# A change to a kernel

A Trainium2 kernel in raw Bass. Each change is traced through the code before it is run; then its result is given, and at the end why.

## The inputs

From the reference program:

~~~python
kernel_name = 'mk_gnn_resnorm_d4_gnn_r8_4d13f4'
~~~

The reference program's inputs, by name, type and shape:

~~~text
x: float32 [6250, 128]
src: int32 [100000]
dst: int32 [100000]
edge_attr_128: float32 [100000, 128]
edge_type_4: int32 [100000]
L0_gnn_W: float32 [4, 128, 128]
L0_gnn_att_vectors: float32 [5, 4, 64]
L0_gnn_confounder_probs: float32 [5]
L0_gnn_edge_importance: float32 [4]
L0_gnn_bias: float32 [128]
L1_gnn_Ws: float32 [3, 128, 128]
L1_gnn_Wd: float32 [3, 128, 128]
L1_gnn_att_s: float32 [3, 4, 32]
L1_gnn_att_d: float32 [3, 4, 32]
L1_gnn_b: float32 [3, 128]
L2_gnn_u: float32 [1, 64]
L2_gnn_w1a: float32 [256, 256]
L2_gnn_b1a: float32 [256]
L2_gnn_w1b: float32 [256, 256]
L2_gnn_b1b: float32 [256]
L2_gnn_w1c: float32 [256, 256]
L2_gnn_b1c: float32 [256]
L2_gnn_w2a: float32 [384, 256]
L2_gnn_b2a: float32 [256]
L2_gnn_w2b: float32 [256, 128]
L2_gnn_b2b: float32 [128]
L3_gnn_weight: float32 [128, 128]
~~~

## The kernel

This version passes the check below. Parts that the changes do not touch are left out, as marked.

~~~python
import concourse.bass as bass
from concourse import mybir
from contextlib import ExitStack
P = 128
N, E, D = 6250, 100000, 128
NT = -(-N // P)
NTP = NT + 1
NPAD = NTP * P
EC = -(-E // (28 * P)) * 28
EPAD = EC * P
H, C, K5, T4 = 4, 32, 5, 4
S = 4
B = 4
U = 2 * B
WIN = 32
IPC = WIN // S
# ... lines 17 to 23 stand in the diff
CL = 60
# ... lines 25 to 27 left out
REC = 20
# ... lines 29 to 33 left out
HID = 256
W2 = 2 * A0
OWN = D + T4 * H * K5
def gnn(nc, xT, src, dst, windows, edge_windows, W0, W0T, attI, attJ, probs, importance, bias0,
        Ws, WsT, Wd, WdT, attS, attD, bias1, w1a, b1a, w1b, b1b, w1c, b1c, w2a, b2a, w2b, b2b,
        w3T, out):
    fp32, bf16, i32, u32, u16 = (mybir.dt.float32, mybir.dt.bfloat16, mybir.dt.int32, mybir.dt.uint32,
                                     mybir.dt.uint16)
    ALU, ACT, AX = mybir.AluOpType, mybir.ActivationFunctionType, mybir.AxisListType
    ds = bass.ds
    V, A, PE, G = nc.vector, nc.scalar, nc.tensor, nc.gpsimd
# ... lines 45 to 51 left out
    tab1_d = [dram(f"table_layer1_{i}", [NPAD, A1], fp32) for i in range(3)]
# ... lines 53 to 56 left out
    with top:
        def sb(name, shape, dt=fp32, ctx=top):
            return ctx.enter_context(nc.sbuf_tensor(name, shape, dt))
        def pb(name, shape, dt=fp32, ctx=top):
            return ctx.enter_context(nc.psum_tensor(name, shape, dt))
        live = []
        def sem(name):
            live.append(nc.alloc_semaphore(name=name))
            return live[-1]
# ... lines 66 to 69 left out
        def bc(ap, axis, n):
            v = ap.unsqueeze(axis)
            shape = list(v.shape)
            shape[axis] = n
            return v.to_broadcast(shape)
        def flat(ap):
            return ap.rearrange("p a c -> p (a c)")
        xr = sb("xr", [P, NTP, D])
        ident = sb("ident", [P, P])
        identb = sb("identb", [P, P], bf16)
        nid = sb("nid", [P, NTP], i32)
# ... lines 81 to 86 stand in the diff
        strict = sb("strict", [P, P])
# ... lines 88 to 92 left out
        bias = sb("bias", [P, 4, D])
        with ExitStack() as ph:
# ... lines 95 to 105 left out
            CB = QG * IPC
            pool1 = sb("pool1", [P, 2 * 2 * CB * REC + 2 * 2 * (CB + IPC) * REC + 2 * QG * 2 * WIN], fp32, ph)
            pool2 = sb("pool2", [P, NTP * OWN], fp32, ph)
            behind, at = carve(pool1, 0, [CL, NT])
            of_cls, at = carve(pool1, at, [CL, NT])
            up_to, at = carve(pool1, at, [CL, NT])
            val, at1 = carve(pool1, at, [NT, 3, NT])
# ... lines 113 to 120 stand in the diff
                for half in range(2):
                    c, at = carve(pool1, at, [CB, REC], i32)
                    cbuf[v].append(c)
            fbuf = []
            for v in range(2):
                fbuf.append([])
                for half in range(2):
                    c, at = carve(pool1, at, [CB + IPC, REC], i32)
                    fbuf[v].append(c)
            we = []
# ... lines 131 to 147 stand in the diff
            oneH = [sb(f"oneH{i}", [P, NT, STEP], bf16, ph) for i in range(2)]
            ones = sb("ones", [P, P], fp32, ph)
            zerob = sb("zerob", [P, P], bf16, ph)
            upto = sb("upto", [P, P], fp32, ph)
            nrev = sb("nrev", [P, NT], fp32, ph)
# ... lines 153 to 158 left out
            strictb = sb("strictb", [P, P], bf16, ph)
# ... lines 160 to 167 stand in the diff
            dmax = sb("dmax", [NT, 1], fp32, ph)
            cnti = sb("cnti", [NT, 2], i32, ph)
# ... lines 170 to 190 left out
            totals = sb("totals", [1, 2], fp32, ph)
            tripi = sb("tripi", [1, 2], i32, ph)
# ... lines 193 to 199 left out
            aJ = sb("aJ", [P, H * K5], fp32, ph)
# ... lines 201 to 207 stand in the diff
                stage.append(c)
                c, at = carve(flat(xr[:, :, :]), at, [OWN])
                stageN.append(c)
            histp = pb("histp", [P, 512], fp32, ph)
            misc = pb("misc", [P, 512], fp32, ph)
            cnt = [pb(f"cnt{w}", [P, 512], fp32, ph) for w in range(2)]
# ... lines 214 to 220 stand in the diff
            wp = sem("score_weights_done")
            w_ok = sem("score_weights_copied")
# ... lines 223 to 230 left out
            hist_done = sem("hist_done")
# ... lines 232 to 250 left out
            rec_out = sem("records_stored")
# ... lines 252 to 258 stand in the diff
            blank = sem("buffers_blank")
            ex = sem("probs_exp_ready")
            own0_out = sem("own_parts_stored")
            xr_ok = sem("own_rows_copied")
            NCONST = 20
            r0 = flat(rhs0[:, :, :])
            block = ph.enter_context(nc.Block())
            def rounds_of(eng):
# ... lines 267 to 275 stand in the diff
                                (bias[:, 1:4, :], bias1.partition_broadcast(P)),
# ... lines 277 to 291 stand in the diff
                        to = sp.value_load(base_q[v][0:1, 0:1], min_val=0, max_val=GMAX - CB)
# ... lines 293 to 298 stand in the diff
                for half, d in enumerate((rec_d, rec0_d)):
                    sp.dma_start(d[:, ds(end, PADI), :], padr[half][:, :, :]).then_inc(rec_out, 16)
                sp.wait_ge(xr_ok, 1)
                sp.dma_start(own0_d, xown[:, :, D:OWN]).then_inc(own0_out, 16)
# ... lines 303 to 308 left out
            def _(pool):
# ... lines 310 to 360 left out
                for j in range(NT):
                    G.indirect_dma_start(out=xown[:, j, :], out_offset=None, in_=node0_d,
                                         in_offset=bass.IndirectOffsetOnAxis(
# ... lines 364 to 390 stand in the diff
                dve.wait_ge(hist_done, 1)
                V.tensor_copy(degIn[:, :], histp[:, 0:NT])
                dve.drain()
                V.tensor_scalar(rsn[:, :], degIn[:, :], float(CL - 1), -1.0, ALU.min, ALU.mult).then_inc(degs, 1)
# ... lines 395 to 437 left out
                last.then_inc(ranks, 1)
                dve.wait_ge(ordered, 1)
                V.tensor_copy(infos[:, :, :], misc[:, 0:2 * NT].rearrange("p (w j) -> p w j", w=2)).then_inc(info_ok, 1)
                V.tensor_copy(nid[:, 0:NT], misc[:, 2 * NT:3 * NT])
# ... lines 442 to 447 stand in the diff
# ... lines 448 to 464 left out
# ... lines 465 to 471 stand in the diff
                V.tensor_scalar(late[:, 0:1], starts[:, 1:2], float(WIN), None, ALU.mult)
# ... lines 473 to 475 left out
                V.drain().then_inc(trips_ok, 1)
# ... lines 477 to 563 left out
                with dve.Fori(0, n) as i:
                    records(i, 0)
                    choose(i + 1, nxt, True)
# ... lines 567 to 573 stand in the diff
# ... lines 574 to 576 left out
# ... lines 577 to 600 stand in the diff
                    at = slice(j * P, (j + 1) * P)
                    for q, (bank, cols, op) in enumerate(((tabp[0], W2, r0[:, 0:W2]), (tabp[1], W2, r0[:, W2:2 * W2]),
                                                          (ownp, OWN, rhsN[:, :]))):
# ... lines 604 to 615 stand in the diff
                for c in counted:
# ... lines 617 to 623 left out
                for l in range(3):
# ... lines 625 to 636 stand in the diff
                PE.matmul(misc[:, NT:2 * NT], ones[:, :], degIn[:, :], start=True, stop=True).then_inc(prefix, 1)
                pe.wait_ge(cls_ok, 1)
                for q in range(CL // CLS):
                    if q:
                        pe.wait_ge(cls_use, q)
# ... lines 642 to 648 stand in the diff
                    last = PE.matmul(misc[:, 0:3 * NT], one_lo[:, j, :], val[:, j, :, :].rearrange("p w j -> p (w j)"),
                                     start=(j == 0), stop=(j == NT - 1))
                last.then_inc(ordered, 1)
# ... lines 652 to 657 left out
                PE.matmul(misc[:, 2:4], ones[0:NT, :], cntf[:, :], start=True, stop=True).then_inc(ends_ps, 1)
                def select(i):
                    pe.wait_ge(sel_ok, i + 1)
                    for w in range(5):
                        last = PE.matmul(misc[:, w * 2 * QG:(w + 1) * 2 * QG], sel_l[:, w, :], oneq[:, :],
# ... lines 663 to 682 stand in the diff
                v = wps[:, 0:160].rearrange("p (t w) -> p t w", t=T4)
                A.activation(rhs0[:, :, D:A0], v[:, :, 0:20], ACT.Copy)
# ... lines 685 to 691 stand in the diff
                                                          (tabp[1], W2, stage[j % STG][:, W2:2 * W2]),
# ... lines 693 to 701 stand in the diff
                        for q in range(QG):
                            r = act.value_load(place_q[v][0:1, q:q + 1], min_val=0, max_val=CB)
                            for half in range(2):
                                last = A.activation(
                                    fbuf[v][half][:, ds(r, IPC), :].rearrange("p u w -> p (u w)").bitcast(u16),
                                    cbuf[v][half][:, q * IPC:(q + 1) * IPC, :].rearrange("p u w -> p (u w)").bitcast(u16),
# ... lines 708 to 713 stand in the diff
            return eng.value_load(trips[0:1, 0:1], min_val=1, max_val=GMAX // U - 3)
        fresh_semaphores()
        h = sb("h", [P, NTP, D])
        def node_table(tag, frm, rhs, pieces, stage, table, source=None):
            with ExitStack() as ph:
# ... lines 719 to 776 left out
                def _(pool):
# ... lines 778 to 782 left out
                    for j in range(NTP):
                        pool.wait_ge(staged, j + 2)
                        G.indirect_dma_start(out=table, out_offset=bass.IndirectOffsetOnAxis(
# ... lines 786 to 792 stand in the diff
            with ExitStack() as ph:
# ... lines 794 to 809 left out
                PROD = (0, 1, 2, 1)
                prod = [*prod, sb(f"prod_{tag}", [P, S, T * D], fp32, ph)]
                carry = [sb(f"carry_{tag}{u}", [P, T * D], fp32, ph) for u in range(2)]
                sums = [[pb(f"sums_{tag}{b}{u}", [P, 512], fp32, ph) for u in range(B)] for b in range(2)]
                rec_in = [sem(f"rec_in_{tag}{b}") for b in range(2)]
                own_in = [sem(f"own_in_{tag}{b}") for b in range(2)]
                rec_read = [sem(f"rec_read_by_vector_{tag}{b}") for b in range(2)]
# ... lines 817 to 823 left out
                summed = sem(f"products_summed_{tag}")
                carried = sem(f"sum_before_shrunk_{tag}")
                z_ok = sem(f"exponential_sums_ready_{tag}")
# ... lines 827 to 832 stand in the diff
                @block.sync
                def _(sp):
                    def fetch(i, b):
# ... lines 836 to 847 left out
                        for u in range(B):
# ... lines 849 to 854 stand in the diff
                            sp.dma_start(sum_d[s][0:NPAD, :].rearrange("(r p) c -> p r c", p=P),
                                         bc(blank, 1, NTP)).then_inc(zeroed, 16)
# ... lines 857 to 865 left out
                def _(pool):
                    def gather(i, b):
                        pool.wait_ge(rec_in[b], (i + 1) * 16 * NREC)
                        for u in range(B):
                            pool.wait_ge(prods, (i * 2 + b) * B + u + 1)
                            pool.sem_inc(gate_p, 1)
                            for s in range(S):
                                at = (idx[b][:, u, s:s + 1] if T > 1 else
                                      rec[b][:, u, R_SRC + s:R_SRC + s + 1]).bitcast(u32)
# ... lines 875 to 880 stand in the diff
# ... lines 881 to 884 left out
                def _(act):
# ... lines 886 to 901 left out
                    with act.Fori(0, n) as i:
                        for b in range(2):
# ... lines 904 to 911 left out
                            for u in range(B):
                                act.wait_ge(carried, k * B + u + 1)
                                act.wait_ge(kept, k * B + u + 2 * B)
                                keep(js[u], run_z[b][:, :, u], sums[b][u - 1] if u else sums[1 - b][B - 1])
                    j = act.value_load(tile[1][0:1, B:B + 1], min_val=0, max_val=NT)
                    act.wait_ge(summed, n * U + 4)
                    act.wait_ge(kept, n * U + 2 * B)
# ... lines 919 to 937 stand in the diff
# ... lines 938 to 1013 left out
                    def weights(k, b):
# ... lines 1015 to 1024 left out
                        V.tensor_tensor_scan(run_z[b][:, :, :].rearrange("p l u -> p (l u)"),
                                             shrink[b][:, 0, :, :].rearrange("p l u -> p (l u)"),
                                             item_z[:, :, :].rearrange("p l u -> p (l u)"), 0.0, ALU.mult, ALU.add
# ... lines 1028 to 1033 stand in the diff
                    n = turns(dve)
# ... lines 1035 to 1040 left out
                    dve.drain()
# ... lines 1042 to 1050 stand in the diff
                            weights(k, b)
# ... lines 1052 to 1059 left out
                            weigh(k, b, 3)
# ... lines 1061 to 1066 stand in the diff
            def vector(dve):
# ... lines 1068 to 1087 left out
        with ExitStack() as att:
            SUMS0 = NTP * T4 * H * (C + 1)
            ROOM0 = NTP * T4 * A0
            big = sb("big", [P, max(ROOM0, SUMS0 + U * S * A0)], fp32, att)
# ... lines 1092 to 1102 left out
            def scratch(T):
                hf = flat(h[:, :, :])
                n = S * T * D
                prod = [hf[:, v * n:(v + 1) * n].rearrange("p (s w) -> p s w", s=S) for v in range(2)]
                zt = hf[:, 2 * n:2 * n + B * S * T4 * H * K5].rearrange(
                    "p (u s w) -> p u s w", u=B, s=S) if T > 1 else None
                return prod, zt
# ... lines 1110 to 1140 left out
                def _(act):
                    ln_s(act)
# ... lines 1143 to 1146 left out
            for b in range(2):
                v, at = room(at, B, S, A1)
# ... lines 1149 to 1164 stand in the diff
                        V.tensor_scalar(s1, a[:, :, :, C], 1e-16, None, ALU.add)
# ... lines 1166 to 1176 left out
                        else:
# ... lines 1178 to 1183 stand in the diff
                            ln_s(act)
# ... lines 1185 to 1200 left out
                def _(sp):
                    for to, frm in ((w1[:, :, :], w1a), (w2[:, :, :], w1b), (w3[:, :, :], w1c), (w4[:, :, :], w2a),
                                    (w5[:, :, :], w2b), (ba[:, :], b1a), (bb[:, :], b1b),
                                    (bcr[:, :], b1c.partition_broadcast(P)), (b4[:, :], b2a.partition_broadcast(P)),
                                    (b5[:, :], b2b.partition_broadcast(P))):
                        sp.dma_start(to, frm).then_inc(wm_in, 16)
                    sp.wait_ge(wm_in, 160)
# ... lines 1208 to 1361 left out
                    def join(i, u):
                        g = i * U + u
                        for f in range(2):
                            dve.wait_ge(lin1, g * 2 + f + 1)
                            V.tensor_tensor(h0[f][:, :], h0[f][:, :], ps1[f][:, :], ALU.add).then_inc(both1, 1)
                        dve.wait_ge(rec_in[u], (i + 1) * 16)
                        dve.wait_ge(lin2, g * 2 + 2)
                        V.tensor_copy(off[u % 2][:, :], rec[u][:, R_ANY:R_ANY + S].bitcast(fp32)).then_inc(masks, 1)
# ... lines 1370 to 1517 left out
                def _(dve):
                    V.tensor_tensor(xr[:, :, :], xr[:, :, :], bc(b5[:, :], 1, NTP), ALU.add)
                    dve.drain()
                    ln_v(dve)
                @block.scalar
                def _(act):
                    ln_s(act)
        fresh_semaphores()
        with ExitStack() as ph:
# ... lines 1527 to 1537 left out
            blank = sb("blank", [P, D], fp32, ph)
# ... lines 1539 to 1561 left out
                def _(sp):
                    sp.dma_start(w3[:, :], w3T).then_inc(w_in, 16)
                    sp.wait_ge(w_in, 16)
# ... lines 1565 to 1576 left out
                def _(dve):
                    V.memset(blank[:, :], 0.0).then_inc(blank_ok, 1)
                    V.tensor_scalar(iso[:, :], degO[:, :], 1.0, None, ALU.max).then_inc(deg_ok, 1)
                    V.tensor_scalar(spare[:, :], place[:, :], float(NT * P), None, ALU.add)
                    dve.wait_ge(root, 1)
                    V.reciprocal(iso[:, :], iso[:, :])
                    dve.drain()
                    V.tensor_tensor(h[:, :, :], xr[:, :, :], bc(iso[:, :], 2, D), ALU.mult)
                @block.scalar
                def _(act):
                    act.wait_ge(deg_ok, 1)
                    A.activation(iso[:, :], iso[:, :], ACT.Sqrt).then_inc(root, 1)
            with nc.Block() as block:
                @block.sync
                def _(sp):
                    n = turns(sp)
                    with sp.Fori(0, n) as i:
                        for u in range(U):
                            sp.wait_ge(used, i * U + u + 1)
                            sp.dma_start(rec[u][:, :], rec_d[:, ds(i * U + u, 1), :]
                                         .rearrange("p a w -> p (a w)")).then_inc(rec_in[u], 16)
# ... lines 1598 to 1618 left out
                def _(act):
                    act.sem_inc(msg_ok, 2)
                    n = turns(act)
                    with act.Fori(0, n) as i:
                        for u in range(U):
                            g, v = i * U + u, u % 2
                            act.wait_ge(msg_ps, g + 3)
                            act.wait_ge(passed, g * S + 2 * S)
                            A.activation(flat(msg[u][:, :, :]), psM[v][:, :], ACT.Copy).then_inc(msg_ok, 1)
# ... lines 1628 to 1677 left out
            with ExitStack() as fi:
# ... lines 1679 to 1714 left out
                    def _(act):
                        A.activation(ison[:, :], degOn[:, :], ACT.Sqrt).then_inc(mroot, 1)
# ... lines 1717 to 1758 left out
                    def _(dve):
                        dve.sem_inc(relud, 1)
                        def body(i, vs):
                            for v in vs:
                                dve.wait_ge(mult, i * 2 + v + 2)
                                x_ = flat(xn[:, ds(i * 2 + v, 1), :])
                                V.scalar_tensor_tensor(x_, pm[v][:, 0:D], 0.0, x_, ALU.max, ALU.add).then_inc(relud, 1)
                        per_tile(dve, body)
                ln_v, ln_s = normalised(xn[:, :, :], sq, mean[:, :], var[:, :], "L3")
                with nc.Block() as block:
                    @block.vector
                    def _(dve):
                        ln_v(dve)
                        V.drain().then_inc(out_ok, 1)
                    @block.scalar
                    def _(act):
                        ln_s(act)
                    @block.sync
                    def _(sp):
                        sp.wait_ge(out_ok, 1)
                        full = N // P
                        sp.dma_start(out[0:full * P, :].rearrange("(j p) c -> p j c", p=P),
                                     xn[:, 0:full, :]).then_inc(out_out, 16)
                        sp.dma_start(out[full * P:N, :], xn[0:N - full * P, full, :]).then_inc(out_out, 16)
                        sp.wait_ge(out_out, 32)
def lay_out(inputs):
    import numpy as np
    g = {k: np.asarray(v) for k, v in inputs.items()}
# ... lines 1787 to 1794 stand in the diff
    arrays["edge_windows"] = np.stack([a[k:k + E + 1] for k in range(S)], axis=1).reshape(E + 1, S * D)
    W0 = g["L0_gnn_W"]
# ... lines 1797 to 1799 left out
    for name, part in (("attI", att[:, :, :C]), ("attJ", att[:, :, C:])):
# ... lines 1801 to 1803 left out
        arrays[name] = a.reshape(D, H * K5)
# ... lines 1805 to 1808 left out
        arrays[name] = g["L1_gnn_" + name].transpose(1, 0, 2)
        arrays[name + "T"] = g["L1_gnn_" + name].transpose(2, 0, 1)
    for name, part in (("attS", g["L1_gnn_att_s"]), ("attD", g["L1_gnn_att_d"])):
# ... lines 1812 to 1814 left out
        arrays[name] = a.reshape(D, 3, H)
# ... lines 1816 to 1827 left out
    arrays = {f"in_{k}": np.ascontiguousarray(v) for k, v in arrays.items()}
# ... lines 1829 to 1834 left out
    arrays, _ = lay_out(inputs)
# ... lines 1836 to 1841 left out
~~~

## The check

Each version is built for the chip and then run in the instruction-level simulator with its race detector on. The run must end, and the outputs must be finite and agree with the reference within bounds. A version can fail by a data race, a semaphore race, a deadlock, NaN or inf, wrong values, a read of memory that it has not written, or a refusal by the build. The simulator fills memory that was never written with NaN and refuses most reads of bytes that still belong to an earlier tile.

## Change 1, to the kernel above

~~~diff
--- before.py
+++ after.py
@@ -17,7 +17,10 @@
 QG = 13
 STEP = 14
 STEPS = EC // (2 * STEP)
-EARLY, MIDDLE = 0, 20
+EARLY, MIDDLE = 12, 28
+HSTEP = 16
+HTURNS = 25
+EC2 = HTURNS * 2 * HSTEP
 STG = 4
 PADI = 2 * U + U
 RMAX = 160
@@ -81,6 +84,9 @@
         degI = sb("degI", [P, NTP])
         degO = sb("degO", [P, NTP])
         degOn = sb("degOn", [P, NT])
+        alone = sb("alone", [P, NT])
+        rlo = sb("rlo", [P, NT], bf16)
+        rhi = sb("rhi", [P, NT], bf16)
         trips = sb("trips", [1, 1], i32)
         iotaT = sb("iotaT", [P, T4])
         place = sb("place", [P, 1])
@@ -113,8 +119,6 @@
             one_lo, at = carve(pool1, 0, [NT, P])
             one_hi, at = carve(pool1, at, [NT, NT])
             assert at <= 3 * CL * NT
-            one_lo2, at = carve(pool1, 0, [NT, P])
-            one_hi2, at = carve(pool1, at, [NT, NT])
             cbuf, at = [], 0
             for v in range(2):
                 cbuf.append([])
@@ -131,17 +135,15 @@
             for v in range(2):
                 c, at = carve(pool1, at, [QG, 2 * WIN], i32)
                 we.append(c)
-            e32, part, at = [], [], 0
-            for w in range(2):
-                c, at = carve(pool2, at, [EC], i32)
-                e32.append(c)
+            part = []
+            e32, at = carve(pool2, 0, [EC], i32)
             for q in range(2):
                 c, at = carve(pool2, at, [EC], i32)
                 part.append(c)
             xTs, at = carve(pool2, at, [NT * P])
             xown, _ = carve(pool2, 0, [NTP, OWN])
-            lo = [sb(f"lo_{w}", [P, EC], bf16, ph) for w in "ds"]
-            hi = [sb(f"hi_{w}", [P, EC], bf16, ph) for w in "ds"]
+            lo = sb("lo_d", [P, EC], bf16, ph)
+            hi = sb("hi_d", [P, EC], bf16, ph)
             wide = sb("wide", [P, P, STEP], bf16, ph)
             row128 = sb("row128", [P, P], bf16, ph)
             oneL = [sb(f"oneL{i}", [P, P, STEP], bf16, ph) for i in range(2)]
@@ -160,8 +162,6 @@
             rank = sb("rank", [P, NT], fp32, ph)
             ranki = sb("ranki", [P, NT], i32, ph)
             rparts = sb("rparts", [P, 2, NT], i32, ph)
-            rlo = sb("rlo", [P, NT], bf16, ph)
-            rhi = sb("rhi", [P, NT], bf16, ph)
             tot = sb("tot", [P, NT], fp32, ph)
             incl = sb("incl", [P, NT], fp32, ph)
             infos = sb("infos", [P, 2, NT], fp32, ph)
@@ -201,7 +201,6 @@
             aS = sb("aS", [P, 3, H], fp32, ph)
             aD = sb("aD", [P, 3, H], fp32, ph)
             rhsN = sb("rhsN", [P, OWN], fp32, ph)
-            b0 = sb("b0", [1, D], fp32, ph)
             stage, stageN, at = [], [], 0
             for v in range(STG):
                 c, at = carve(flat(xr[:, :, :]), at, [T4 * A0])
@@ -214,7 +213,7 @@
             tabp = [pb(f"tabp{q}", [P, 512], fp32, ph) for q in range(2)]
             ownp = pb("ownp", [P, 512], fp32, ph)
             wps = pb("wps", [P, 512], fp32, ph)
-            edges_in = [sem("edges_in_d"), sem("edges_in_s")]
+            edges_in = sem("edges_in_d")
             cst2 = sem("consts_first")
             w_in = sem("weights_in")
             x_in = sem("features_in")
@@ -252,7 +251,6 @@
             trips_ok = sem("trip_counts_ready")
             pads_ok = sem("pad_records_ready")
             rows_in = sem("rows_in")
-            degO_ps = sem("out_degrees_ordered")
             gate_p, gate_s, gate_a = sem("pool_gate_records"), sem("sync_gate_records"), sem("act_gate_records")
             gate_v = sem("vector_gate_records")
             mx = sem("probs_max_ready")
@@ -267,9 +265,9 @@
                 return eng.value_load(rounds[0:1, 0:1], min_val=1, max_val=RMAX)
             @block.sync
             def _(sp):
-                sp.dma_start(e32[0][:, :], dst).then_inc(edges_in[0], 16)
+                sp.dma_start(e32[:, :], dst).then_inc(edges_in, 16)
                 for to, frm in ((wT[:, :, :], W0T), (aI[:, :], attI), (aJ[:, :], attJ),
-                                (rhs0[:, :, 0:D], W0), (b0[:, :], bias0.partition_broadcast(1)),
+                                (rhs0[:, :, 0:D], W0), (bias[:, 0, :], bias0.partition_broadcast(P)),
                                 (wsT[:, :, :], WsT), (wdT[:, :, :], WdT),
                                 (aS[:, :, :], attS), (aD[:, :, :], attD), (rhs1[:, :, 0:D], Ws),
                                 (impt[:, :], importance.partition_broadcast(P)),
@@ -277,15 +275,12 @@
                                 (soft[:, :], probs.partition_broadcast(P))):
                     sp.dma_start(to, frm).then_inc(w_in, 16)
                 sp.dma_start(xTs[:, :], xT).then_inc(x_in, 16)
-                sp.dma_start(e32[1][:, :], src).then_inc(edges_in[1], 16)
-                for j in range(NT):
+                sp.sem_inc(rec_out, 64)
+                def store_table(j):
                     sp.wait_ge(tab_sb, 3 * j + 3)
                     sp.dma_start(tab0_d[j * P:(j + 1) * P, :], stage[j % STG][:, :]).then_inc(tab_out[j % STG], 16)
                     sp.dma_start(node0_d[j * P:(j + 1) * P, :], stageN[j % STG][:, :]).then_inc(tab_out[j % STG], 16)
-                sp.wait_ge(trips_ok, 1)
-                sp.sem_inc(rec_out, 64)
-                n = rounds_of(sp)
-                with sp.Fori(0, n) as i:
+                def store_records(i):
                     for v in range(2):
                         sp.wait_ge(packed[v], i + 2)
                         sp.sem_inc(gate_s, 1)
@@ -293,6 +288,15 @@
                         sp.wait_ge(rec_out, (i * 2 + v) * 32 + 64)
                         for half, d in enumerate((rec_d, rec0_d)):
                             sp.dma_start(d[:, ds(to, CB), :], fbuf[v][half][:, 0:CB, :]).then_inc(rec_out, 16)
+                for j in range(MIDDLE):
+                    store_table(j)
+                store_records(0)
+                for j in range(MIDDLE, NT):
+                    store_table(j)
+                sp.wait_ge(trips_ok, 1)
+                n = rounds_of(sp)
+                with sp.Fori(1, n) as i:
+                    store_records(i)
                 end = sp.value_load(tripi[0:1, 0:1], min_val=0, max_val=GMAX - PADI)
                 sp.wait_ge(pads_ok, 2)
                 sp.wait_ge(rec_out, n * 64 + 64)
@@ -364,27 +368,22 @@
                                              ap=nid[:, j:j + 1].bitcast(u32), axis=0)).then_inc(rows_in, 16)
             @block.vector
             def _(dve):
-                def split(w):
-                    dve.wait_ge(edges_in[w], 16)
-                    V.tensor_scalar(part[0][:, :], e32[w][:, :], P - 1, None, ALU.bitwise_and)
-                    V.tensor_scalar(part[1][:, :], e32[w][:, :], 7, None, ALU.arith_shift_right)
-                    dve.drain()
-                    V.tensor_copy(lo[w][:, :], part[0][:, :])
-                    V.tensor_copy(hi[w][:, :], part[1][:, :])
-                    dve.drain()
-                def one_hots(w, first, last):
-                    with dve.Fori(first, last) as i:
-                        for v in range(2):
-                            dve.wait_ge(counted[v], i + w * STEPS + 1)
-                            at = (i * 2 + v) * STEP
-                            V.tensor_tensor(oneL[v][:, :, :], bc(lo[w][:, ds(at, STEP)], 1, P),
-                                            wide[:, :, :], ALU.is_equal)
-                            V.tensor_tensor(oneH[v][:, :, :], bc(hi[w][:, ds(at, STEP)], 1, NT),
-                                            wide[:, 0:NT, :], ALU.is_equal).then_inc(onehot[v], 1)
-                split(0)
+                dve.wait_ge(edges_in, 16)
+                V.tensor_scalar(part[0][:, :], e32[:, :], P - 1, None, ALU.bitwise_and)
+                V.tensor_scalar(part[1][:, :], e32[:, :], 7, None, ALU.arith_shift_right)
+                dve.drain()
+                V.tensor_copy(lo[:, :], part[0][:, :])
+                V.tensor_copy(hi[:, :], part[1][:, :])
+                dve.drain()
                 dve.wait_ge(cst2, NCONST)
-                one_hots(0, 0, STEPS)
-                split(1)
+                with dve.Fori(0, STEPS) as i:
+                    for v in range(2):
+                        dve.wait_ge(counted[v], i + 1)
+                        at = (i * 2 + v) * STEP
+                        V.tensor_tensor(oneL[v][:, :, :], bc(lo[:, ds(at, STEP)], 1, P),
+                                        wide[:, :, :], ALU.is_equal)
+                        V.tensor_tensor(oneH[v][:, :, :], bc(hi[:, ds(at, STEP)], 1, NT),
+                                        wide[:, 0:NT, :], ALU.is_equal).then_inc(onehot[v], 1)
                 V.tensor_copy(identb[:, :], ident[:, :])
                 V.tensor_copy(strictb[:, :], strict[:, :])
                 V.tensor_copy(onesb[:, :], ones[:, :])
@@ -442,6 +441,7 @@
                 V.tensor_copy(degI[:, 0:NT], misc[:, NT:2 * NT])
                 V.memset(degI[:, NT:NTP], 0.0)
                 V.memset(degO[:, NT:NTP], 0.0)
+                V.tensor_scalar(alone[:, :], nrev[:, :], float(8191 - N) + 0.5, None, ALU.is_lt)
                 V.tensor_scalar(nid[:, NT:NTP], place[:, :], float(NT * P), None, ALU.add)
                 dve.wait_ge(turned, 1)
                 V.tensor_reduce(dmax[:, :], cnt[1][0:NT, P:2 * P], AX.X, ALU.max)
@@ -465,7 +465,7 @@
                 V.tensor_tensor(starts[:, :], ends[:, :], cntf[:, :], ALU.subtract)
                 V.tensor_scalar(rgrid[:, :], rgrid[:, :], totals[:, 1:2], None, ALU.is_lt)
                 V.tensor_copy(tripi[:, 0:1], totals[:, 0:1])
-                V.tensor_scalar(tripi[:, 1:2], totals[:, 0:1], float(U - 1), None, ALU.add)
+                V.tensor_scalar(tripi[:, 1:2], totals[:, 0:1], float(U - 1), float(U * (HTURNS + 1)), ALU.add, ALU.max)
                 dve.drain()
                 V.tensor_reduce(roundf[:, :], rgrid[:, :], AX.X, ALU.add)
                 V.tensor_scalar(trips[:, :], tripi[:, 1:2], U.bit_length() - 1, None, ALU.arith_shift_right)
@@ -567,7 +567,6 @@
                     records(i, 1)
                     V.tensor_copy(chunk[:, :, :], nxt[:, :, :])
                     dve.drain()
-                one_hots(1, 0, STEPS)
                 V.tensor_reduce(tot[:, 0:1], soft[:, :], AX.X, ALU.max)
                 dve.drain()
                 V.tensor_scalar(soft[:, :], soft[:, :], tot[:, 0:1], None, ALU.subtract).then_inc(mx, 1)
@@ -577,24 +576,12 @@
                 V.reciprocal(tot[:, 2:3], tot[:, 1:2])
                 dve.drain()
                 V.tensor_scalar(soft[:, :], soft[:, :], tot[:, 2:3], None, ALU.mult)
-                dve.wait_ge(hist_done, 2)
                 dve.wait_ge(rec_out, n * 64 + 64)
                 V.memset(xown[:, NT:NTP, :], 0.0)
-                V.tensor_copy(degOn[:, :], histp[:, 0:NT])
-                dve.drain()
-                V.tensor_tensor(one_hi2[:, :, :], bc(rhi[:, :], 2, NT), bc(row128[:, 0:NT], 1, NT), ALU.is_equal)
-                V.tensor_tensor(one_lo2[:, :, :], bc(rlo[:, :], 2, P), bc(row128[:, :], 1, NT), ALU.is_equal)
-                dve.drain()
-                V.tensor_tensor(one_hi2[:, :, :], one_hi2[:, :, :], bc(degOn[:, :], 2, NT), ALU.mult).then_inc(ranks, 1)
-                V.tensor_scalar(incl[:, :], nrev[:, :], float(8191 - N) + 0.5, None, ALU.is_lt)
-                dve.drain()
-                V.tensor_tensor(degOn[:, :], degOn[:, :], incl[:, :], ALU.max)
                 dve.wait_ge(rows_in, 16 * NT)
                 for v in range(STG):
                     dve.wait_ge(tab_out[v], 32 * uses(v))
-                V.tensor_copy(xr[:, :, :], xown[:, :, 0:D]).then_inc(xr_ok, 1)
-                dve.wait_ge(ordered, 2)
-                V.tensor_copy(degO[:, 0:NT], cnt[0][:, 0:NT])
+                V.tensor_tensor(xr[:, :, :], xown[:, :, 0:D], bc(bias[:, 0, :], 1, NTP), ALU.add).then_inc(xr_ok, 1)
             @block.tensor
             def _(pe):
                 def table_tile(j):
@@ -604,12 +591,9 @@
                         if j:
                             pe.wait_ge(tab_sb, (j - 1) * 3 + q + 1)
                         last = PE.matmul(bank[:, 0:cols], xTs[:, at], op, start=True, stop=True)
-                        if q == 2:
-                            last = PE.matmul(bank[:, 0:D], ones[0:1, :], b0[:, :], start=False, stop=True,
-                                             skip_group_check=True)
                         last.then_inc(tab_ps, 1)
-                def count(w, i, v):
-                    pe.wait_ge(onehot[v], i + 1 + w * STEPS)
+                def count(i, v):
+                    pe.wait_ge(onehot[v], i + 1)
                     for t in range(STEP):
                         last = PE.matmul(histp[:, 0:NT], oneL[v][:, :, t], oneH[v][:, :, t], start=False, stop=False)
                     last.then_inc(counted[v], 1)
@@ -625,12 +609,9 @@
                     PE.matmul(wps[:, 160 + 8 * l:164 + 8 * l], wsT[:, l, :], aS[:, l, :], start=True, stop=True)
                     last = PE.matmul(wps[:, 164 + 8 * l:168 + 8 * l], wdT[:, l, :], aD[:, l, :], start=True, stop=True)
                 last.then_inc(wp, 1)
-                pe.wait_ge(w_ok, 1)
-                pe.wait_ge(rhsn_ok, 1)
-                pe.wait_ge(x_in, 16)
-                for i in range(STEPS):
+                with pe.Fori(0, STEPS) as i:
                     for v in range(2):
-                        count(0, i, v)
+                        count(i, v)
                 PE.matmul(histp[:, 0:NT], zerob[:, :], zerob[:, 0:NT], start=False, stop=True).then_inc(hist_done, 1)
                 pe.wait_ge(degs, 1)
                 PE.matmul(misc[:, 0:NT], strict[:, :], degIn[:, :], start=True, stop=True)
@@ -642,7 +623,10 @@
                     c = flat(in_cls[:, q * CLS:(q + 1) * CLS, :])
                     PE.matmul(cnt[0][:, 0:CLS * NT], strictb[:, :], c, start=True, stop=True)
                     PE.matmul(cnt[1][:, 0:CLS * NT], onesb[:, :], c, start=True, stop=True).then_inc(cls_cnt, 1)
-                for j in range(EARLY, MIDDLE):
+                pe.wait_ge(w_ok, 1)
+                pe.wait_ge(rhsn_ok, 1)
+                pe.wait_ge(x_in, 16)
+                for j in range(EARLY):
                     table_tile(j)
                 pe.wait_ge(ranks, 1)
                 for j in range(NT):
@@ -663,20 +647,14 @@
                                          start=True, stop=True)
                     last.then_inc(sel_ps, 1)
                 select(0)
+                for j in range(EARLY, MIDDLE):
+                    table_tile(j)
+                select(1)
                 for j in range(MIDDLE, NT):
                     table_tile(j)
                 n = rounds_of(pe)
-                with pe.Fori(0, n) as i:
+                with pe.Fori(1, n) as i:
                     select(i + 1)
-                PE.matmul(histp[:, 0:NT], zerob[:, :], zerob[:, 0:NT], start=True, stop=False)
-                with pe.Fori(0, STEPS) as i:
-                    for v in range(2):
-                        count(1, i, v)
-                PE.matmul(histp[:, 0:NT], zerob[:, :], zerob[:, 0:NT], start=False, stop=True).then_inc(hist_done, 1)
-                pe.wait_ge(ranks, 2)
-                for j in range(NT):
-                    last = PE.matmul(cnt[0][:, 0:NT], one_lo2[:, j, :], one_hi2[:, j, :], start=(j == 0), stop=(j == NT - 1))
-                last.then_inc(ordered, 1)
             @block.scalar
             def _(act):
                 act.wait_ge(wp, 1)
@@ -685,7 +663,7 @@
                 A.activation(rhsN[:, D:OWN].rearrange("p (t w) -> p t w", t=T4), v[:, :, 20:40], ACT.Copy)
                 A.activation(rhs1[:, :, D:D + 2 * H], wps[:, 160:184].rearrange("p (l w) -> p l w", l=3), ACT.Copy
                              ).then_inc(w_ok, 1)
-                for j in range(NT):
+                def stage_tile(j):
                     if j >= STG:
                         act.wait_ge(tab_out[j % STG], j // STG * 32)
                     for q, (bank, cols, to) in enumerate(((tabp[0], W2, stage[j % STG][:, 0:W2]),
@@ -693,9 +671,7 @@
                                                           (ownp, OWN, stageN[j % STG][:, :]))):
                         act.wait_ge(tab_ps, j * 3 + q + 1)
                         A.activation(to, bank[:, 0:cols], ACT.Copy).then_inc(tab_sb, 1)
-                act.wait_ge(trips_ok, 1)
-                n = rounds_of(act)
-                with act.Fori(0, n) as i:
+                def pack(i):
                     for v in range(2):
                         act.wait_ge(rec_ok[v], i + 1)
                         act.sem_inc(gate_a, 1)
@@ -708,6 +684,15 @@
                                     ACT.Copy)
                             last = A.drain()
                         last.then_inc(packed[v], 1)
+                for j in range(MIDDLE):
+                    stage_tile(j)
+                pack(0)
+                for j in range(MIDDLE, NT):
+                    stage_tile(j)
+                act.wait_ge(trips_ok, 1)
+                n = rounds_of(act)
+                with act.Fori(1, n) as i:
+                    pack(i)
                 act.wait_ge(mx, 1)
                 A.activation(soft[:, :], soft[:, :], ACT.Exp).then_inc(ex, 1)
         def turns(eng):
@@ -786,7 +771,7 @@
                             ap=nid[:, j:j + 1].bitcast(u32), axis=0), in_=stage[:, j, :], in_offset=None
                         ).then_inc(rows_out, 16)
                     pool.wait_ge(rows_out, 16 * NTP)
-        def attention(tag, T, table, own, acc, g, prod, zt, blank=None):
+        def attention(tag, T, table, own, acc, g, prod, zt, blank=None, count=None):
             L = T * H
             ZW = H * K5 if T > 1 else H
             OW = T * ZW
@@ -827,6 +812,13 @@
                 tiles_read = sem(f"tiles_read_{tag}")
                 kept = sem(f"sums_kept_{tag}")
                 blank_ok, zeroed = sem(f"zeros_ready_{tag}"), sem(f"sums_zeroed_{tag}")
+                if count is not None:
+                    ids, halves, lo, hi, wide, oneL, oneH, none = count
+                    ids_in, wide_ok = sem("sources_in"), sem("wide_ready")
+                    onehot = [sem(f"source_one_hot{b}") for b in range(2)]
+                    counted = [sem(f"source_counted{b}") for b in range(2)]
+                    hist_ok = sem("sources_counted")
+                    HIST = slice(256, 256 + NT)
                 NREC = 3 if T > 1 else 1
                 ahead = T > 1
                 block = ph.enter_context(nc.Block())
@@ -849,6 +841,8 @@
                             j = sp.value_load(rec[b][0:1, u, R_J:R_J + 1], min_val=0, max_val=NT)
                             sp.dma_start(ob[b][:, u, :], own[:, ds(j, 1), :].rearrange("p a w -> p (a w)")
                                          ).then_inc(own_in[b], 16)
+                    if count is not None:
+                        sp.dma_start(ids, src).then_inc(ids_in, 16)
                     if blank is not None:
                         sp.wait_ge(blank_ok, 1)
                         for s in range(S):
@@ -875,6 +869,9 @@
                                 G.indirect_dma_start(out=g[b][:, u, s, :], out_offset=None, in_=table,
                                                      in_offset=bass.IndirectOffsetOnAxis(ap=at, axis=0)
                                                      ).then_inc(gathered[b], 16)
+                    if count is not None:
+                        G.iota(wide, [[1, P], [0, HSTEP]], base=0, channel_multiplier=0,
+                               allow_small_or_imprecise_dtypes=True).then_inc(wide_ok, 1)
                     n = turns(pool)
                     with pool.Fori(0, n) as i:
                         for b in range(2):
@@ -919,19 +916,43 @@
                     keep(j, run_z[1][:, :, B], sums[1][B - 1])
                 @block.tensor
                 def _(pe):
-                    pe.sem_inc(summed, 4)
-                    n = turns(pe)
-                    with pe.Fori(0, n) as i:
+                    def turn(i, counting):
                         for b in range(2):
                             for u in range(B):
                                 pe.wait_ge(prods, (i * 2 + b) * B + u + 1 + 2 * B)
                                 pe.wait_ge(kept, (i * 2 + b) * B + u + 2)
+                                if counting and u == 0:
+                                    pe.wait_ge(onehot[b], i + 1)
+                                    for t in range(HSTEP):
+                                        last = PE.matmul(sums[b][0][:, HIST], oneL[b][:, :, t], oneH[b][:, :, t],
+                                                         start=False, stop=False, skip_group_check=True)
+                                    last.then_inc(counted[b], 1)
                                 for s in range(S):
                                     PE.matmul(sums[b][u][:, 0:T * D], ident[:, :], prod[PROD[u]][:, s, :],
-                                              start=(s == 0), stop=False)
+                                              start=(s == 0), stop=False, skip_group_check=True)
                                 pe.wait_ge(carried, (i * 2 + b) * B + u + 1)
                                 PE.matmul(sums[b][u][:, 0:T * D], ident[:, :], carry[u % 2][:, :],
-                                          start=False, stop=True).then_inc(summed, 1)
+                                          start=False, stop=True, skip_group_check=True).then_inc(summed, 1)
+                    pe.sem_inc(summed, 4)
+                    n = turns(pe)
+                    if count is None:
+                        with pe.Fori(0, n) as i:
+                            turn(i, False)
+                    else:
+                        pe.wait_ge(wide_ok, 2)
+                        for b in range(2):
+                            PE.matmul(sums[b][0][:, HIST], identb[:, :], none[:, 0:NT],
+                                      start=True, stop=False, skip_group_check=True)
+                            pe.sem_inc(counted[b], 1)
+                        with pe.Fori(0, HTURNS) as i:
+                            turn(i, True)
+                        with pe.Fori(HTURNS, n) as i:
+                            turn(i, False)
+                        pe.wait_ge(kept, n * U + 2 * B + 1)
+                        for b in range(2):
+                            last = PE.matmul(sums[b][0][:, HIST], identb[:, :], none[:, 0:NT],
+                                             start=False, stop=True, skip_group_check=True)
+                        last.then_inc(hist_ok, 1)
                 @block.vector
                 def _(dve):
                     def scores(i, b):
@@ -1028,6 +1049,16 @@
                                              ).then_inc(z_ok, 1)
                     if blank is not None:
                         V.memset(blank, 0.0).then_inc(blank_ok, 1)
+                    if count is not None:
+                        V.memset(none, 0.0).then_inc(wide_ok, 1)
+                        dve.wait_ge(ids_in, 16)
+                        V.tensor_scalar(halves[0], ids, P - 1, None, ALU.bitwise_and)
+                        V.tensor_scalar(halves[1], ids, 7, None, ALU.arith_shift_right)
+                        dve.drain()
+                        V.tensor_copy(lo, halves[0])
+                        V.tensor_copy(hi, halves[1])
+                        dve.drain()
+                        dve.wait_ge(wide_ok, 2)
                     for c in rec_read:
                         dve.sem_inc(c, 1)
                     dve.sem_inc(prods, 2 * B)
@@ -1042,9 +1073,15 @@
                     if ahead:
                         scores(0, 0)
                         maxima(0, 0)
-                    with dve.Fori(0, n) as i:
+                    def turn(i, counting):
                         for b in range(2):
                             k = i * 2 + b
+                            if counting:
+                                dve.wait_ge(counted[b], i + 1)
+                                at = (i * 2 + b) * HSTEP
+                                V.tensor_tensor(oneL[b], bc(lo[:, ds(at, HSTEP)], 1, P), wide, ALU.is_equal)
+                                V.tensor_tensor(oneH[b], bc(hi[:, ds(at, HSTEP)], 1, NT), wide[:, 0:NT, :],
+                                                ALU.is_equal).then_inc(onehot[b], 1)
                             if not ahead:
                                 scores(i, b)
                                 maxima(k, b)
@@ -1061,6 +1098,18 @@
                             if ahead:
                                 maxima(k + 1, 1 - b)
                             carry_on(k, b, 3)
+                    if count is None:
+                        with dve.Fori(0, n) as i:
+                            turn(i, False)
+                    else:
+                        with dve.Fori(0, HTURNS) as i:
+                            turn(i, True)
+                        with dve.Fori(HTURNS, n) as i:
+                            turn(i, False)
+                        dve.wait_ge(hist_ok, 1)
+                        V.tensor_copy(degOn[:, :], sums[0][0][:, HIST])
+                        dve.drain()
+                        V.tensor_tensor(degOn[:, :], degOn[:, :], sums[1][0][:, HIST], ALU.add)
         def normalised(v, t, mean, var, tag):
             half = sem(f"variance_{tag}")
             root = sem(f"root_{tag}")
@@ -1149,16 +1198,69 @@
                 g1.append(v)
             s1, at = room(at, NT, H)
             zeros, at = room(at, D)
+            def room_of(at, dt, *shape):
+                size = 1
+                for k in shape:
+                    size *= k
+                words = size if dt in (fp32, i32) else size // 2
+                names = "abcd"[:len(shape)]
+                return big[:, at:at + words].bitcast(dt).rearrange(
+                    f"p ({' '.join(names)}) -> p {' '.join(names)}", **dict(zip(names, shape))), at + words
+            spare1 = at
+            ids, at = room_of(at, i32, EC2)
+            halves = []
+            for w in range(2):
+                v, at = room_of(at, i32, EC2)
+                halves.append(v)
+            lo, at = room_of(at, bf16, EC2)
+            hi, at = room_of(at, bf16, EC2)
+            wide, at = room_of(at, bf16, P, HSTEP)
+            oneL, oneH = [], []
+            for b in range(2):
+                v, at = room_of(at, bf16, P, HSTEP)
+                oneL.append(v)
+                v, at = room_of(at, bf16, NT, HSTEP)
+                oneH.append(v)
+            none, at = room_of(at, bf16, P)
+            one_lo, at = room_of(spare1, fp32, NT, P)
+            one_hi, at = room_of(at, fp32, NT, NT)
+            row128, at = room_of(at, fp32, P)
+            count = (ids, halves, lo, hi, wide, oneL, oneH, none)
+            def order_degrees(ph):
+                degp = pb("degp", [P, 512], fp32, ph)
+                row_ok, one_ok, deg_ps = sem("row_ready"), sem("rank_one_hots_ready_d"), sem("out_degrees_ordered")
+                def pool_part(pool):
+                    G.iota(row128, [[1, P]], base=0, channel_multiplier=0,
+                           allow_small_or_imprecise_dtypes=True).then_inc(row_ok, 1)
+                def vector_part(dve):
+                    dve.wait_ge(row_ok, 1)
+                    V.tensor_tensor(one_hi, bc(rhi[:, :], 2, NT), bc(row128[:, 0:NT], 1, NT), ALU.is_equal)
+                    V.tensor_tensor(one_lo, bc(rlo[:, :], 2, P), bc(row128, 1, NT), ALU.is_equal)
+                    dve.drain()
+                    V.tensor_tensor(one_hi, one_hi, bc(degOn[:, :], 2, NT), ALU.mult)
+                    V.drain().then_inc(one_ok, 1)
+                    V.tensor_tensor(degOn[:, :], degOn[:, :], alone[:, :], ALU.max)
+                    dve.wait_ge(deg_ps, 1)
+                    V.tensor_copy(degO[:, 0:NT], degp[:, 0:NT])
+                def tensor_part(pe):
+                    pe.wait_ge(one_ok, 1)
+                    for j in range(NT):
+                        last = PE.matmul(degp[:, 0:NT], one_lo[:, j, :], one_hi[:, j, :], start=(j == 0), stop=(j == NT - 1))
+                    last.then_inc(deg_ps, 1)
+                return pool_part, vector_part, tensor_part
             for l in range(3):
                 node_table(f"L1{l}", h, rhs1,
                            [(0, 0, D + 2 * H, rhs1[:, l, :],
                              [(0, A1, lambda t: flat(stage1[:, ds(t, 1), :])),
                               (A1, A1 + H, lambda t: flat(own1[:, ds(t, 1), :]))])],
                            stage1, tab1_d[l])
-                attention(f"L1{l}", 1, tab1_d[l], own1, acc1, g1, *scratch(1), blank=zeros if l == 0 else None)
+                attention(f"L1{l}", 1, tab1_d[l], own1, acc1, g1, *scratch(1), blank=zeros if l == 0 else None,
+                          count=count if l == 0 else None)
                 if l == 2:
                     ln_v, ln_s = normalised(xr[:, :, :], h[:, :, :], mean[:, :], var[:, :], "L1")
-                with nc.Block() as block:
+                with ExitStack() as ph:
+                    block = ph.enter_context(nc.Block())
+                    parts = order_degrees(ph) if l == 0 else None
                     @block.vector
                     def _(dve):
                         a = acc1[:, 0:NT, :].rearrange("p j (l c) -> p j l c", c=C + 1)
@@ -1178,6 +1280,16 @@
                             V.tensor_tensor(xr[:, :, :], xr[:, :, :], h[:, :, :], ALU.add)
                             dve.drain()
                             ln_v(dve)
+                        if l == 0:
+                            dve.drain()
+                            parts[1](dve)
+                    if l == 0:
+                        @block.gpsimd
+                        def _(pool):
+                            parts[0](pool)
+                        @block.tensor
+                        def _(pe):
+                            parts[2](pe)
                     if l == 2:
                         @block.scalar
                         def _(act):
@@ -1787,8 +1899,8 @@
     def padded(a, rows, value=0):
         return np.concatenate([a, np.full((rows - a.shape[0],) + a.shape[1:], value, a.dtype)])
     arrays = {"xT": padded(g["x"], NT * P).T}
-    for name in ("src", "dst"):
-        arrays[name] = padded(g[name], EPAD, NT * P).reshape(P, EC)
+    for name, columns in (("src", EC2), ("dst", EC)):
+        arrays[name] = padded(g[name], columns * P, NT * P).reshape(P, columns)
     s, t = padded(g["src"], E + WIN + 1), padded(g["edge_type_4"], E + WIN + 1)
     arrays["windows"] = np.stack([a[k:k + E + 1] for a in (s, t) for k in range(WIN)], axis=1)
     a = padded(g["edge_attr_128"], E + S + 1)
~~~

### Trace

1. Hunks in order.
 - Constants: EARLY 12, MIDDLE 28, HSTEP 16, HTURNS 25, EC2 = 25·2·16 = 800.
 - `alone`, `rlo`, `rhi` move to or appear at the top level; `one_lo2`/`one_hi2` go.
 - `e32`, `lo`, `hi` become single; `b0` goes and `bias[:, 0, :]` is loaded instead.
 - The sync, tensor and scalar queues interleave table tiles with record rounds: `store_table`, `store_records`, `stage_tile`, `pack`.
 - The source histogram leaves phase one. `tripi[:, 1:2]` gains a floor.
 - `attention` gains `count`, with HIST = columns 256..304 of `sums[b][0]`.
 - `order_degrees` adds bank `degp`, three semaphores and views of `big`.
 - `src` is laid out as 800 columns.

2. Sizes. NT = 49, NTP = 50. EC: 100000/3584 rounds up to 28, so EC = 784 and STEPS = 28. Source slots are 800·128 = 102400, at least E. The padding value is 6272, whose high part is 49. `wide[:, 0:NT, :]` holds 0..48, so padding matches no column. The last counted slice starts at (24·2+1)·16 = 784 and ends at 800, inside `lo`.

3. Does the turn count cover 25 counting turns? `tripi[:, 1:2]` is at least 8·26 = 208, and 208 >> 3 = 26. So n ≥ 26 and `Fori(HTURNS, n)` runs at least once. The counting loop is always complete.

4. Can the reordered first phase deadlock? PE runs tiles 0..11, ordering, `select(0)`, tiles 12..27, `select(1)`, tiles 28..48. Scalar stages 0..27, then `pack(0)`, then 28..48; sync stores in the same pattern. Round 0 on Vector needs `select(0)` and, through `choose(i + 1, ...)`, `select(1)`. Of the table tiles, `select(1)` needs only those below 28, which Scalar and sync serve before `pack(0)` and `store_records(0)`. Tile 28 then needs `pack(0)` finished, which needs round 0 on Vector and nothing later on PE. The order is consistent. The preload `sp.sem_inc(rec_out, 64)` now precedes the first wait at 64, so that wait is met.

5. Bias. The b0 matmul added bias into columns 0..D of `ownp`; now `xr` gets `xown + bias[:, 0, :]`, with `bias` as a top-level tensor loaded on `w_in`. No line on which Vector waits for `w_in` is printed, so that order is not judged. Legality: both operands are SBUF.

6. Counting handshake. Vector turn (i, b) waits `counted[b] >= i + 1`; PE preloads 1 after the zero matmul. At i = 0 it passes; at i = 12 it needs 13, given by PE's turn 11; at i = 24 it needs 25, given by turn 23. PE waits `onehot[b] >= i + 1`, incremented by the Vector instruction just before the scores. PE first waits `prods`, which Vector raises later in that same turn, after the one-hots. No cycle appears.

7. Closing wait: `pe.wait_ge(kept, n * U + 2 * B + 1)`. Scalar at item g waits kept ≥ g + 2B and then keeps, so a keep at g leaves g + 2B + 1 if each keep increments once. The final keep follows a wait at n·U + 2B and gives n·U + 2B + 1. The wait can be met; the increment line itself is left out.

8. PSUM sharing. In layer 1, T·D = 128, so the sums use columns 0..127 of `sums[b][0]` and HIST uses 256..304 of the same 2 KiB bank, in all four quadrants. The suspicion: do the two open groups survive each other's `start`? The opening matmul, `start=True` on HIST, clears the bank's bits, writes zeros, and sets the HIST bits. Turn 0, b = 0: sixteen matmuls with `start=False` add onto set bits, so HIST holds the counts of slots 0..15. Then `start=(s == 0)` issues a first matmul on columns 0..127 of that bank.

9. The Trainium skill's PSUM page says a first_mm matmul clears the written-bits of the whole 2 KiB bank on the quadrants it writes, not only its own columns, and that another open group's next matmul then overwrites its partial sum with no error. So after turn 0's s = 0 matmul the HIST bits are clear while the data stays. Turn 1's t = 0 count matmul has `start=False` on clear bits: it overwrites turn 0's counts and sets the bits; t = 1..15 add. A middle turn, i = 12, holds only its own 16 columns. Turn 24 leaves HIST with slots 768..783 (b = 0) and 784..799 (b = 1), and its sums matmul clears the bits again. `skip_group_check=True` silences the group check and changes no flag.

10. The closing matmul. Turns 25..n−1 do not count, and each clears the bits. Then `PE.matmul(sums[b][0][:, HIST], identb, none, start=False, stop=True)` meets clear bits and overwrites HIST with zeros. This refines step 9: even the last turn's counts are lost. `degOn` = 0 + 0 for every node, on every schedule.

11. Consumers. `order_degrees` multiplies one-hots by zero, so `degO` is 0, and `iso` uses max(degO, 1) = 1, finite but wrong. `degOn` becomes max(0, `alone`). `alone` tests `nrev < 8191 - N + 0.5`; if `nrev` is 8191 minus the node number (its definition is left out), it is 1 only for numbers ≥ 6250, the padding rows. Real nodes keep 0. Then `A.activation(ison[:, :], degOn[:, :], ACT.Sqrt)` yields 0. The consumer of `ison` is left out. The one purpose visible for lifting padding rows to 1 is to keep a reciprocal of the root finite, as `V.reciprocal(iso...)` does for its twin. If so, infinity appears in 6250 rows, and layer norm makes NaN of them.

12. Remaining places, briefly.
 - `order_degrees`: `one_ok` rides on a drain, so `degOn` is overwritten only after the multiply has read it; `row_ok` covers `row128`; the degp group is alone in its bank, with start at j = 0.
 - `V.tensor_tensor(degOn, degOn, sums[1][0][:, HIST])` has one PSUM input, which is legal, and a drain precedes it.
 - The pool iota into `wide` and the memset of `none` both feed `wide_ok`; both waits are for 2, so they need both increments.
 - Views of `big`: count takes 7120 words and the ordering views 8801; the start `spare1` rests on left-out lines, so the total cannot be formed.
 - `degp` is allocated after its Block is entered; the printed lines do not show that this matters.

13. Weighing. No certain race, deadlock or refusal was found ahead of step 10. The certain fault is the erased source histogram. Its first visible form is infinity if the hidden line inverts `ison`, and otherwise finite wrong values. The `alone` guard points to the inversion, so the forecast is non-finite values, with wrong values as the close second.

Verdict before the run: it produces NaN or inf (chance of passing: 14 in 100).

### Result

The version failed with a data race.

~~~text
RaceCondition: Single-core race (core 0)
READ(pool2) without proper synchronization with prior op WRITE(pool2) which is DVE instruction #312, but this READ is only synchronized with DVE instructions through #310.
Prior Instruction I-939 : DVE Memset wait:S[records_stored]>=R[DVE_tmp_936] out=[dt.float32@pool2_set+10192:[[10400, 128], [1, 208]]] mode=Const constant=0 
Current Instruction I-945 : DVE TensorTensor wait:S[table_rows_stored3]>=384 out=[dt.float32@xr_set:[[6400, 128], [1, 6400]]] in=[dt.float32@pool2_set:[[10400, 128], [208, 50], [1, 128]], dt.float32@bias_set:[[512, 128], [0, 50], [1, 128]]] op=AluOpType.add  update:S[own_rows_copied]++1
~~~

## Trying a fix

The message names a write and a read by the same engine. I-939, DVE instruction #312, is `V.memset(xown[:, NT:NTP, :], 0.0)` in `pool2`, at byte 10192. I-945 is the `V.tensor_tensor` that forms `xr` from `xown[:, :, 0:D]`, and it is ordered behind DVE only through #310. `xown` has 50 rows of 208 words, so row 49 starts at word 10192, and the [208, 50] read includes it. The waits between the two concern `rows_in` and `tab_out`, which say nothing of the memset's completion. The change removed the degree block that stood between them with its `dve.drain()` calls, and one of those had covered the memset. A repair can supply a completed memset before the read. A drain directly behind the memset does so and leaves the gathers and stores untouched. The other printed write-then-read pairs on Vector that the change adds have a drain between them.

~~~diff
--- before.py
+++ after.py
@@ -579,4 +579,5 @@
                 dve.wait_ge(rec_out, n * 64 + 64)
                 V.memset(xown[:, NT:NTP, :], 0.0)
+                dve.drain()
                 dve.wait_ge(rows_in, 16 * NT)
                 for v in range(STG):
~~~

The drain completes the memset before `xr` is formed, so the reported pair is ordered. It adds no count, no space and no wait that another engine serves. The main risk is the fault that this race hid: steps 8 to 10 of the trace find that `start=(s == 0)` clears the written-bits of HIST in the shared bank. If the simulator clears the whole bank, the out-degrees are lost and the next result is non-finite or wrong values. That risk weighs more than the race itself. Chance of passing: 42 in 100.

The patched version produced NaN or inf.

~~~text
NonfiniteError: ison has 800000 nonfinite elements, 99.64923469387756%
~~~

### A second try, on top of the first

The first fault is gone: the race on `pool2` no longer shows, and the fault it hid now does. `ison` has 800000 nonfinite elements, and 800000 is 6250·128, a multiple of the real rows; 6250 of 6272 rows is 99.649%, the fraction printed. Steps 9 to 11 of the trace found this. In `turn`, `start=(s == 0)` on `sums[b][0]` clears the written-bits of HIST, so each turn's counts overwrite the last and the closing matmul writes zeros. `degOn` is 0 for every real row, and the root is likely inverted in a left-out line. The bank holds sums as well, so a count cannot stay open there. A repair has to move each turn's counts into `degOn` before the next overwrites them, after Scalar's last read of that bank, and to drop the closing matmul.

~~~diff
--- before.py
+++ after.py
@@ -819,5 +819,4 @@
                     onehot = [sem(f"source_one_hot{b}") for b in range(2)]
                     counted = [sem(f"source_counted{b}") for b in range(2)]
-                    hist_ok = sem("sources_counted")
                     HIST = slice(256, 256 + NT)
                 NREC = 3 if T > 1 else 1
@@ -927,5 +926,5 @@
                                     for t in range(HSTEP):
                                         last = PE.matmul(sums[b][0][:, HIST], oneL[b][:, :, t], oneH[b][:, :, t],
-                                                         start=False, stop=False, skip_group_check=True)
+                                                         start=(t == 0), stop=(t == HSTEP - 1), skip_group_check=True)
                                     last.then_inc(counted[b], 1)
                                 for s in range(S):
@@ -944,15 +943,9 @@
                         for b in range(2):
                             PE.matmul(sums[b][0][:, HIST], identb[:, :], none[:, 0:NT],
-                                      start=True, stop=False, skip_group_check=True)
-                            pe.sem_inc(counted[b], 1)
+                                      start=True, stop=True, skip_group_check=True).then_inc(counted[b], 1)
                         with pe.Fori(0, HTURNS) as i:
                             turn(i, True)
                         with pe.Fori(HTURNS, n) as i:
                             turn(i, False)
-                        pe.wait_ge(kept, n * U + 2 * B + 1)
-                        for b in range(2):
-                            last = PE.matmul(sums[b][0][:, HIST], identb[:, :], none[:, 0:NT],
-                                             start=False, stop=True, skip_group_check=True)
-                        last.then_inc(hist_ok, 1)
                 @block.vector
                 def _(dve):
@@ -1053,4 +1046,5 @@
                     if count is not None:
                         V.memset(none, 0.0).then_inc(wide_ok, 1)
+                        V.memset(degOn[:, :], 0.0)
                         dve.wait_ge(ids_in, 16)
                         V.tensor_scalar(halves[0], ids, P - 1, None, ALU.bitwise_and)
@@ -1080,4 +1074,7 @@
                             if counting:
                                 dve.wait_ge(counted[b], i + 1)
+                                dve.wait_ge(kept, k * B + 2)
+                                V.tensor_tensor(degOn[:, :], degOn[:, :], sums[b][0][:, HIST], ALU.add)
+                                dve.drain()
                                 at = (i * 2 + b) * HSTEP
                                 V.tensor_tensor(oneL[b], bc(lo[:, ds(at, HSTEP)], 1, P), wide, ALU.is_equal)
@@ -1108,8 +1105,9 @@
                         with dve.Fori(HTURNS, n) as i:
                             turn(i, False)
-                        dve.wait_ge(hist_ok, 1)
-                        V.tensor_copy(degOn[:, :], sums[0][0][:, HIST])
-                        dve.drain()
-                        V.tensor_tensor(degOn[:, :], degOn[:, :], sums[1][0][:, HIST], ALU.add)
+                        dve.wait_ge(kept, n * U + 2 * B + 1)
+                        for b in range(2):
+                            dve.wait_ge(counted[b], HTURNS + 1)
+                            V.tensor_tensor(degOn[:, :], degOn[:, :], sums[b][0][:, HIST], ALU.add)
+                            dve.drain()
         def normalised(v, t, mean, var, tag):
             half = sem(f"variance_{tag}")
~~~

Each turn's counts start afresh and are added to `degOn` before `onehot[b]` lets the tensor queue overwrite them; turn 0 adds the opening zeros and the tail adds turn 24, so 25 slices per bank are summed. The `kept` count equals the tensor queue's own for that item, so a deadlock is unlikely. The new risks are a semaphore race on `kept`, whose preload is left out, and a fault in `order_degrees` that only correct degrees would reveal. Chance of passing: 73 in 100.

The patched version passed the check.

The runs confirm both faults and, by `ison`, step 11's real rows; the patched version, not run on a chip, passed. It cures both: the drain completes the memset, and each turn's counts reach `degOn`. In every counting turn Vector now also waits on `kept` and drains. A drain right before the `xr` sum would also serve. The first try's "at byte 10192" is wrong: 10192 is a word offset. The second try's "a count cannot stay open there" and "has to" are too strict: with the sums' columns zeroed by Vector before each use and no `start=True` on their matmuls, the written-bits of HIST would stay set; this was not run. `kept`'s preload is unprinted.

## Why change 1 failed

The Trainium skill's VectorE page decides the first fault: program order on Vector does not make a read after a write safe. Before the change, the `dve.drain()` calls in the degree block protected these rows.

Harm on a chip is unsettled. The page measures stale reads between consecutive operations, but here row 49 comes after 49·128 = 6272 elements of the read; not run.

The second fault falls under the rule of step 9: a first matmul clears the written-bits of its whole bank on the quadrants it writes.

The trace in hindsight. Step 5 went wrong. It quoted `xown + bias[:, 0, :]`, noted the bias load without judging its order, checked legality, and never asked who last wrote `xown`. Listing the removed drains with the deleted lines would have shown the gap. Step 13's "No certain race" falls with it.

The second fault, in steps 8 to 10, holds. It lies in a later phase, so the race hid it until the first try.

Step 11's infinity rested on an inferred reciprocal. The first try's run bore out its forecast of nonfinite values in 6250 rows, though the line that inverts `ison` stays unprinted. The turn counts in steps 2 and 3 and the view sizes in step 12 recount correctly.

To carry over. When a change deletes a block between a Vector write and a Vector read of the same bytes, list the drains and waits that go with the block and check that a drain, or a wait that follows the write's completion, still separates the pair. A wait on another engine's or a DMA's semaphore orders the pair only if the increments it needs come after that completion.
